# Softmax normalisation moved from the Vector engine to GpSimd, with paired reciprocals, and the routing and transpose steps rescheduled in the shared timeline

A Trainium2 kernel in raw Bass, reviewed for correctness before it was run.

## The reference

~~~python
import numpy as np
import jax
import jax.numpy as jnp
def _softmax(x, axis=-1):
    return jax.nn.softmax(x, axis=axis)
def _gelu(x):
    return jax.nn.gelu(x, approximate=True)
def _silu(x):
    return jax.nn.silu(x)
def _sigmoid(x):
    return jax.nn.sigmoid(x)
def _layernorm(x, axis=-1, eps=1e-05):
    m = jnp.mean(x, axis=axis, keepdims=True)
    v = jnp.var(x, axis=axis, keepdims=True)
    return (x - m) / jnp.sqrt(v + eps)
def _scatter_add(tgt, idx, src, axis=0):
    return tgt.at[idx].add(src)
def _segment_sum(src, seg, n):
    return jax.ops.segment_sum(src, seg, n)
kernel_name = 'mk_xattn_ffn_d1_seqx_r4_4917d7'
def setup_inputs(seed: int=0):
    np.random.seed(seed)
    _w = jnp.asarray
    def _rec_inputs():
        import jax
        import jax.numpy as jnp
        _rk = jax.random.key(seed)
        x = 7.22e-05 + 1 * jax.random.normal(jax.random.fold_in(_rk, 1), (16, 256, 256), jnp.float32)
        _lenS = 256 - jax.random.randint(jax.random.fold_in(_rk, 7), (16,), 0, max(1, 256 // 4) + 1, jnp.int32)
        _lenS2 = 256 - jax.random.randint(jax.random.fold_in(_rk, 8), (16,), 0, max(1, 256 // 4) + 1, jnp.int32)
        _ctx_768P = jax.random.normal(jax.random.fold_in(_rk, 11), (16, 16, 192), jnp.float32)
        _ctx_768c = jax.random.dirichlet(jax.random.fold_in(_rk, 511), 0.3 * jnp.ones((16,), jnp.float32), (16, 256))
        _ctx_768t = jnp.einsum('bsk,bkd->bsd', _ctx_768c, _ctx_768P)
        _ctx_768t = _ctx_768t * jax.lax.rsqrt(jnp.mean(jnp.square(_ctx_768t)) + 1e-12) * 0.953939
        ctx_768 = -0.000191848 + 0.999787 * (_ctx_768t + 0.3 * jax.random.normal(jax.random.fold_in(_rk, 611), (16, 256, 192), jnp.float32))
        return (x, ctx_768)
    x, ctx_768 = _rec_inputs()
    def _L0_xattn_setup():
        import jax, jax.numpy as jnp
        import numpy as np
        HEADS = 16
        DIM_HEAD = 64
        QUERY_DIM = 256
        CONTEXT_DIM = 192
        INNER = HEADS * DIM_HEAD
        SCALE = DIM_HEAD ** (-0.5)
        key = jax.random.key(seed)
        ks = jax.random.split(key, 7)
        B, Sq, Skv = (4, 512, 512)
        x = jax.random.normal(ks[0], (B, Sq, QUERY_DIM), dtype=jnp.float32)
        context = jax.random.normal(ks[1], (B, Skv, CONTEXT_DIM), dtype=jnp.float32)
        w_q = jax.random.normal(ks[2], (QUERY_DIM, INNER), dtype=jnp.float32) / np.sqrt(QUERY_DIM)
        w_k = jax.random.normal(ks[3], (CONTEXT_DIM, INNER), dtype=jnp.float32) / np.sqrt(CONTEXT_DIM)
        w_v = jax.random.normal(ks[4], (CONTEXT_DIM, INNER), dtype=jnp.float32) / np.sqrt(CONTEXT_DIM)
        w_o = jax.random.normal(ks[5], (INNER, QUERY_DIM), dtype=jnp.float32) / np.sqrt(INNER)
        b_o = jax.random.normal(ks[6], (QUERY_DIM,), dtype=jnp.float32) * 0.02
        return {'x': x, 'context': context, 'w_q': w_q, 'w_k': w_k, 'w_v': w_v, 'w_o': w_o, 'b_o': b_o}
    _L0_xattn_all = _L0_xattn_setup()
    _L0_xattn_in = {k: v for k, v in _L0_xattn_all.items() if k in ('w_q', 'w_k', 'w_v', 'w_o', 'b_o')}
    del _L0_xattn_all
    def _L0_ffn_setup():
        import math
        import jax, jax.numpy as jnp
        import numpy as np
        D_MODEL = 256
        D_HIDDEN = 1024
        N_EXPERTS = 8
        TOP_K = 2
        CAPACITY_FACTOR = 1.25
        key = jax.random.key(seed)
        ks = jax.random.split(key, 8)
        s = 0.02
        x = jax.random.normal(ks[0], (4, 512, D_MODEL), dtype=jnp.float32)
        router_w = jax.random.normal(ks[1], (D_MODEL, N_EXPERTS), dtype=jnp.float32) * s
        router_b = jnp.zeros((N_EXPERTS,), dtype=jnp.float32)
        w1 = jax.random.normal(ks[2], (N_EXPERTS, D_MODEL, D_HIDDEN), dtype=jnp.float32) * s
        b1 = jnp.zeros((N_EXPERTS, D_HIDDEN), dtype=jnp.float32)
        w2 = jax.random.normal(ks[3], (N_EXPERTS, D_HIDDEN, D_MODEL), dtype=jnp.float32) * s
        b2 = jnp.zeros((N_EXPERTS, D_MODEL), dtype=jnp.float32)
        return {'x': x, 'router_w': router_w, 'router_b': router_b, 'w1': w1, 'b1': b1, 'w2': w2, 'b2': b2}
    _L0_ffn_all = _L0_ffn_setup()
    _L0_ffn_in = {k: v for k, v in _L0_ffn_all.items() if k in ('router_w', 'router_b', 'w1', 'b1', 'w2', 'b2')}
    del _L0_ffn_all
    return {'x': x, 'ctx_768': ctx_768, 'L0_xattn_w_q': _L0_xattn_in['w_q'], 'L0_xattn_w_k': _L0_xattn_in['w_k'], 'L0_xattn_w_v': _L0_xattn_in['w_v'], 'L0_xattn_w_o': _L0_xattn_in['w_o'], 'L0_xattn_b_o': _L0_xattn_in['b_o'], 'L0_ffn_router_w': _L0_ffn_in['router_w'], 'L0_ffn_router_b': _L0_ffn_in['router_b'], 'L0_ffn_w1': _L0_ffn_in['w1'], 'L0_ffn_b1': _L0_ffn_in['b1'], 'L0_ffn_w2': _L0_ffn_in['w2'], 'L0_ffn_b2': _L0_ffn_in['b2']}
def reference(x, ctx_768, L0_xattn_w_q, L0_xattn_w_k, L0_xattn_w_v, L0_xattn_w_o, L0_xattn_b_o, L0_ffn_router_w, L0_ffn_router_b, L0_ffn_w1, L0_ffn_b1, L0_ffn_w2, L0_ffn_b2):
    import jax
    import jax.numpy as jnp
    def _L0_xattn_ref(x, context, w_q, w_k, w_v, w_o, b_o):
        import jax, jax.numpy as jnp
        import numpy as np
        HEADS = 16
        DIM_HEAD = 64
        QUERY_DIM = 256
        CONTEXT_DIM = 192
        INNER = HEADS * DIM_HEAD
        SCALE = DIM_HEAD ** (-0.5)
        B, Sq, _ = x.shape
        Skv = context.shape[1]
        q = (x @ w_q).reshape(B, Sq, HEADS, DIM_HEAD).transpose(0, 2, 1, 3)
        k = (context @ w_k).reshape(B, Skv, HEADS, DIM_HEAD).transpose(0, 2, 1, 3)
        v = (context @ w_v).reshape(B, Skv, HEADS, DIM_HEAD).transpose(0, 2, 1, 3)
        sim = jnp.einsum('bhid,bhjd->bhij', q, k) * SCALE
        attn = jax.nn.softmax(sim, axis=-1)
        out = jnp.einsum('bhij,bhjd->bhid', attn, v)
        out = out.transpose(0, 2, 1, 3).reshape(B, Sq, INNER)
        return out @ w_o + b_o
    def _L0_ffn_ref(x, router_w, router_b, w1, b1, w2, b2):
        import math
        import jax, jax.numpy as jnp
        import numpy as np
        D_MODEL = 256
        D_HIDDEN = 1024
        N_EXPERTS = 8
        TOP_K = 2
        CAPACITY_FACTOR = 1.25
        B, T, D = x.shape
        N = B * T
        E = N_EXPERTS
        capacity = max(1, math.ceil(N / E * CAPACITY_FACTOR))
        x_flat = x.reshape(N, D)
        logits = x_flat.astype(jnp.float32) @ router_w + router_b
        gates = jax.nn.softmax(logits, axis=-1)
        _, topk_idx = jax.lax.top_k(gates, TOP_K)
        expert_mask = jax.nn.one_hot(topk_idx, E, dtype=jnp.int32).sum(1)
        pos = jnp.cumsum(expert_mask, axis=0) - 1
        expert_mask = expert_mask * (pos < capacity)
        valid = expert_mask > 0
        pos_c = jnp.where(valid, pos, capacity)
        e_idx = jnp.broadcast_to(jnp.arange(E), (N, E))
        dispatched = x_flat[:, None, :] * valid[:, :, None].astype(x.dtype)
        buf = jnp.zeros((E, capacity + 1, D), x.dtype).at[e_idx.ravel(), pos_c.ravel()].add(dispatched.reshape(N * E, D))
        buf = buf[:, :capacity]
        h = jax.nn.gelu(jnp.einsum('ecd,edh->ech', buf, w1) + b1[:, None, :], approximate=False)
        out = jnp.einsum('ech,ehd->ecd', h, w2) + b2[:, None, :]
        pos_g = jnp.minimum(pos_c, capacity - 1)
        gathered = out[e_idx, pos_g]
        weights = (gates * valid).astype(x.dtype)
        y = jnp.einsum('ned,ne->nd', gathered, weights)
        return y.reshape(B, T, D)
    x = x + _L0_xattn_ref(_layernorm(x, axis=-1), ctx_768, L0_xattn_w_q, L0_xattn_w_k, L0_xattn_w_v, L0_xattn_w_o, L0_xattn_b_o)
    x = x + _L0_ffn_ref(_layernorm(x, axis=-1), L0_ffn_router_w, L0_ffn_router_b, L0_ffn_w1, L0_ffn_b1, L0_ffn_w2, L0_ffn_b2)
    return x
_drawn_inputs = setup_inputs
def setup_inputs(seed=0):
    import zlib
    import numpy as np
    out = dict(_drawn_inputs(seed))
    spreads = {'L0_ffn_router_b': (0.0, 0.522), 'L0_ffn_b1': (0.0, 0.8), 'L0_ffn_b2': (0.0, 0.451)}
    factors = {'L0_xattn_b_o': 3.004, 'L0_ffn_w1': 2.932, 'L0_ffn_w2': 2.731}
    for name, (base, spread) in spreads.items():
        noise = np.random.default_rng([zlib.crc32(name.encode()), seed]).standard_normal(out[name].shape)
        drawn = base * np.exp(spread * noise) if base else spread * noise
        out[name] = jnp.asarray(drawn.astype(out[name].dtype))
    for name, factor in factors.items():
        out[name] = (out[name] * factor).astype(out[name].dtype)
    return out
~~~

## The kernel before

This version passed the check below.

Parts that the change does not touch are left out, as marked.

~~~python
from contextlib import ExitStack
import concourse.bass as bass
from concourse import mybir
F32 = mybir.dt.float32
F32R = mybir.dt.float32r
BF16 = mybir.dt.bfloat16
I32 = mybir.dt.int32
ALU = mybir.AluOpType
ACT = mybir.ActivationFunctionType
AX = mybir.AxisListType
P = 128
B, S, D = 16, 256, 256
CD = 192
HD = 64
INNER = 1024
PAIRS = INNER // P
ST = S // P
DC = D // P
NE, HID = 8, 1024
HC = HID // P
N = B * S
CAP = -(-N * 5 // (NE * 4))
ET = CAP // P
EPS = 1e-5
SCALE = HD ** -0.5
BIG = 65536.0
ID, GATE = D, D + 1
ROW = D + 1 + NE
HALF = CAP // 2
PERIODS = B * PAIRS // 2
PER_B = PAIRS // 2
UNITS = 4
XRING = 4
TURNS = -(-ET // 2)
TURN_AFTER = (3, 5, 7)
WSPLITS = 4
SPLITS = [(0, 0), (1, 0), (2, 0), (0, 1), (1, 1), (2, 1), (3, 0), (3, 1)]
assert CAP == ET * P and CAP % 2 == 0 and HALF <= 512
def timeline():
    out = [("ln1_stats", 0), ("ctx", 0), ("split", 0), ("ln1", 0), ("split", 1), ("xt", 0), ("q", 0), ("k", 0),
           ("split", 2), ("split", 3)]
    for m in range(PERIODS + 2):
        b, r = divmod(m, PER_B)
        live, turned, more = m < PERIODS, 1 <= m < PERIODS + 1, m + 1 < PERIODS
        if live:
            out += [("scores", m), ("max", m), ("exp0", m), ("exp1", m), ("norm0", m)]
        if m >= 2:
            out += [("pv", m - 2)]
        if live:
            out += [("exp2", m), ("norm1", m)]
        if more:
            out += [("q", m + 1)]
        if turned:
            out += [("turn0", m - 1)]
        if live:
            out += [("exp3", m), ("norm2", m), ("norm3", m)]
        if more:
            out += [("k", m + 1)]
        if turned:
            out += [("turn1", m - 1)]
        out += {0: [("split", 4)], 1: [("split", 5)], 2: [("split", 6)], 3: [("split", 7)]}.get(m, [])
        if b + 1 < B:
            out += {0: [("ln1_stats", b + 1), ("ctx", b + 1)], 1: [("ln1", b + 1)]}.get(r, [])
        if b >= 2:
            out += {1: [("ln2", b - 2)], 2: [("x2t", b - 2)], 3: [("gate", b - 2), ("rank", b - 2)]}.get(r, [])
        if live:
            out += [("v", m)]
        if turned:
            out += [("turn2", m - 1)]
        if r == 1 and b + 1 < B:
            out += [("xt", b + 1)]
        if r == 2 and b >= 1:
            out += [("o", ST * (b - 1))]
        if r == 0 and 2 <= b < B:
            out += [("o", ST * (b - 2) + 1), ("ln2_stats", b - 2)]
        if r == 3 and b == B - 1:
            out += [("o", ST * (b - 1) + 1), ("ln2_stats", b - 1)]
        if b >= 2:
            out += {2: [("logits", b - 2)], 3: [("pos", b - 2), ("slot", b - 2)]}.get(r, [])
        if turned:
            out += [("turn3", m - 1)]
        if b >= 2 and r == 3:
            out += [("pick", b - 2)]
        if m == PERIODS:
            out += [("ln2", B - 2), ("x2t", B - 2), ("logits", B - 2), ("gate", B - 2), ("rank", B - 2)]
        if m == PERIODS + 1:
            out += [("pos", B - 2), ("slot", B - 2), ("pick", B - 2)]
    out = [step for at, step in enumerate(out) if step not in out[:at]]
    out += [("o", ST * B - 2), ("o", ST * B - 1)]
    out += [(stage, B - 1) for stage in ("ln2_stats", "ln2", "x2t", "logits", "gate", "rank", "pos", "slot", "pick")]
    return out
def w_piece(w, cut):
    n = w.shape[1] // (WSPLITS // 2)
    return w[:, cut * n:(cut + 1) * n, :]
TIMELINE = timeline()
WORK_BANKS = 3
WORKS = [(s, n) for s, n in TIMELINE if s in ("xt", "q", "k", "v", "pv", "o", "x2t", "logits", "pos")]
WORK_READ = {"xt": "xt_lo", "q": "q_lo", "k": "k_lo", "v": "v_sb", "pv": "a_lo", "o": "x2", "x2t": "x2t_sb",
             "logits": "biased", "pos": "slots"}
def build(nc, x, ctxt, wq, wk, wv, wo, bo, rw, rb, w1, b1, w2, b2, out):
    es = ExitStack()
    with es:
        sems = {}
        def sem(name):
            if name not in sems:
                sems[name] = es.enter_context(nc.semaphore("s_" + name))
            return sems[name]
        def sb(stack, name, shape, dt=F32):
            return stack.enter_context(nc.sbuf_tensor(name, [P, *shape], dt))
        psum = es.enter_context(nc.psum_tensor("psum", [P, 8, 512], F32))
        table = nc.dram_tensor("slot_table", [NE * CAP, ROW], F32, kind="Internal").ap()
        ident = sb(es, "ident", [P])
        b1t = sb(es, "b1t", [NE, HC])
        first = ExitStack()
        wqh, wql = (sb(first, n, [DC, INNER], F32R) for n in ("wqh", "wql"))
        wkh, wkl = (sb(first, n, [2, INNER], F32R) for n in ("wkh", "wkl"))
        wvh, wvl = (sb(first, n, [2, INNER], F32R) for n in ("wvh", "wvl"))
        rest = ExitStack()
        woh, wol = (sb(rest, n, [PAIRS, D], F32R) for n in ("woh", "wol"))
        xin = sb(rest, "xin", [XRING, ST, D])
        xn = sb(rest, "xn", [ST, D])
# ... lines 122 to 129 left out
        v = sb(rest, "v", [2, ST, INNER])
        prob = sb(rest, "prob", [2, UNITS, ST, S])
        probt = sb(rest, "probt", [2, UNITS, ST, S])
        early = ExitStack()
        sb(early, "before_wo", [PAIRS, S])
# ... lines 135 to 140 left out
        row = sb(rest, "row", [2, ST, ROW])
        x2t = sb(rest, "x2t", [DC, S])
        bo_all = sb(rest, "bo_all", [D])
        rwt = sb(rest, "rwt", [DC, NE])
# ... lines 145 to 152 left out
        dumpi = sb(rest, "dumpi", [ET], I32)
        negmax = sb(rest, "negmax", [2, UNITS, ST])
        total = sb(rest, "total", [2, UNITS, ST])
        invtot = sb(rest, "invtot", [2, UNITS, ST])
        stats = sb(rest, "stats", [ST, 6])
        mean_var = {n: sb(rest, n + "_mean_var", [ST, 2]) for n in ("ln1", "ln2")}
        rstd = {n: sb(rest, n + "_rstd", [ST]) for n in ("ln1", "ln2")}
        shifted, newton, power = (sb(rest, n, [ST]) for n in ("shifted", "newton", "power"))
        logit, lexp, gates = (sb(rest, n, [ST, NE]) for n in ("logit", "lexp", "gates"))
        lmax, lsum, linv = (sb(rest, n, [ST]) for n in ("lmax", "lsum", "linv"))
        above, equal = (sb(rest, n, [ST, NE, NE]) for n in ("above", "equal"))
        rank, slot, valid, lowkey, highkey = (sb(rest, n, [ST, NE])
                                              for n in ("rank", "slot", "valid", "lowkey", "highkey"))
        chosen = sb(rest, "chosen", [ST, NE], BF16)
# ... lines 167 to 287 left out
        def _(pool):
# ... lines 289 to 293 left out
            def link_as(name, ins):
                ins.then_inc(sem(name), 1)
                told[name] = told.get(name, 0) + 1
                pool.wait_ge(sem(name), told[name])
            told = {}
# ... lines 299 to 314 left out
            def inverse_root(which, n):
# ... lines 316 to 318 left out
                root = rstd[which][:, :]
                link(pool.tensor_scalar(shifted[:, :], mean_var[which][:, :, 1], EPS, None, ALU.add))
                link(pool.tensor_tensor(root, shifted[:, :], power[:, :], ALU.pow))
                link(pool.tensor_tensor(newton[:, :], root, root, ALU.mult))
                link(pool.tensor_tensor(newton[:, :], newton[:, :], shifted[:, :], ALU.mult))
                link(pool.tensor_scalar(newton[:, :], newton[:, :], -0.5, 1.5, ALU.mult, ALU.add))
                link_as(f"{which}_rstd", pool.tensor_tensor(root, root, newton[:, :], ALU.mult))
            def ln1(b):
                pool.wait_ge(sem("const_in"), 48)
                pool.wait_ge(sem("ln1"), b + 1)
                for t in range(ST):
                    link_as("residual", pool.tensor_tensor(xin[:, b % XRING, t, :], xin[:, b % XRING, t, :],
                                                           bo_all[:, :], ALU.add))
            def constants():
                link(pool.memset(upto[:, :], 1.0))
                link(pool.affine_select(out=upto[:, :], in_=upto[:, :], compare_op=ALU.is_ge, fill=0.0, base=0,
                                        pattern=[[1, P]], channel_multiplier=-1))
                link(pool.memset(ones[:, :], 1.0))
                link(pool.memset(before[:, :], 0.0))
                link(pool.memset(lower[:, :, :], 1.0))
                link(pool.affine_select(out=lower[:, :, :], in_=lower[:, :, :], compare_op=ALU.is_gt, fill=0.0,
                                        base=0, pattern=[[1, NE], [-1, NE]], channel_multiplier=0))
                link(pool.iota(slot0i[:, :], pattern=[[CAP, NE]], base=-1, channel_multiplier=0))
                link(pool.iota(dumpi[:, :], pattern=[[P, ET]], base=N, channel_multiplier=1))
                link(pool.iota(toki[:, :], pattern=[[P, ST]], base=0, channel_multiplier=1))
                link(pool.tensor_copy(slot0[:, :], slot0i[:, :]))
                link(pool.tensor_copy(tok[:, :], toki[:, :]))
                link(pool.memset(blank[:, :, :], 0.0))
                link_as("blank", pool.tensor_copy(blank[:, :, ID], dumpi[:, :]))
            def slots(b):
                if b == 0:
                    pool.wait_ge(sem("table_clear"), 16 * NE)
                pool.wait_ge(sem("picks"), b + 1)
                for k in range(2):
                    for t in range(ST):
                        pool.indirect_dma_start(
                            out=table, out_offset=bass.IndirectOffsetOnAxis(ap=picki[:, b % 2, k, t:t + 1], axis=0),
                            in_=row[:, b % 2, t, :], in_offset=None, bounds_check=NE * CAP - 1,
                            oob_is_err=False).then_inc(sem("scatter"), 16)
                pool.wait_ge(sem("scatter"), 16 * 2 * ST * (b + 1))
            did = set()
            for stage, n in TIMELINE:
                if stage == "ctx":
                    ctx(n)
                if stage in ("ln1_stats", "ln2_stats"):
                    inverse_root(stage[:3], n)
                if stage == "ln1":
                    if n == 1 and "c" not in did:
                        did.add("c")
                        constants()
                    ln1(n)
                if stage == "pick":
                    slots(n)
            all_stored(pool)
            for e in range(NE):
                pool.wait_ge(sem("rowi"), e + 1)
                if e >= 1:
                    pool.wait_ge(sem("added"), 16 * ET * e)
                for s in range(ET):
                    pool.wait_ge(sem("y"), ET * e + s + 1)
                    pool.indirect_dma_start(
                        out=out_rows, out_offset=bass.IndirectOffsetOnAxis(ap=rowi[:, e % 2, s:s + 1], axis=0),
                        in_=y[:, e % 2, s, :], in_offset=None, bounds_check=N + CAP - 1, oob_is_err=True,
                        compute_op=ALU.add).then_inc(sem("added"), 16)
        @block.tensor
        def _(pe):
            work = {w: n for n, w in enumerate(WORKS)}
            def bank(stage, n):
                at = work[stage, n]
                if at >= WORK_BANKS:
                    s, m = WORKS[at - WORK_BANKS]
                    pe.wait_ge(sem(WORK_READ[s]), m + 1)
                return psum[:, 5 + at % WORK_BANKS, :]
            def products(dst, terms):
                for j, (lhs, rhs) in enumerate(terms):
                    mm = pe.matmul(dst, lhs, rhs, start=(j == 0), stop=(j == len(terms) - 1))
                return mm
            def xt(b):
                dst = bank("xt", b)
                pe.wait_ge(sem("ln1"), b + 1)
                for k in range(DC):
                    for t in range(ST):
                        mm = pe.transpose(dst[:, k * S + t * P:k * S + (t + 1) * P],
                                          xn[:, t, k * P:(k + 1) * P], ident[:, :])
                mm.then_inc(sem("xt"), 1)
            def q(n):
                b, dst = n // 4, bank("q", n)
# ... lines 406 to 426 left out
            def v_(n):
                b, half, t = n // 4, n % 4 // 2, n % 2
                dst = bank("v", n)
                pe.wait_ge(sem("ctx"), b + 1)
                if n in (0, 2):
                    pe.wait_ge(sem("split_lo"), 3 if n == 0 else 6)
                cols, tt = slice(half * 512, half * 512 + 512), slice(t * P, (t + 1) * P)
                products(dst, [(c0h[:, b % 2, tt], wvh[:, 0, cols]), (c0l[:, b % 2, tt], wvh[:, 0, cols]),
                               (c0h[:, b % 2, tt], wvl[:, 0, cols]), (c1s[:, b % 2, tt], wvh[:, 1, cols]),
                               (c1s[:, b % 2, tt], wvl[:, 1, cols])]).then_inc(sem("v"), 1)
            def scores(m):
                pe.wait_ge(sem("q_lo"), m + 1)
                pe.wait_ge(sem("k_lo"), m + 1)
                terms = ((qh, kh), (qh, kl), (ql, kh))
                for cc in range(2):
                    if m >= 1:
                        pe.wait_ge(sem("exp"), UNITS * (m - 1) + 2 * (cc + 1))
                    for qb in range(ST):
                        cols = slice(qb * P, (qb + 1) * P)
                        for j, (a, w) in enumerate(terms):
                            for h in range(2):
# ... lines 448 to 450 left out
                                if qb == ST - 1 and j == len(terms) - 1:
                                    mm.then_inc(sem("scores"), 1)
            def turn(m, u):
                at = UNITS * m + u
                if at >= 1:
                    pe.wait_ge(sem("probt"), at)
                pe.wait_ge(sem("norm"), at + 1)
                for qb in range(ST):
                    for kb in range(ST):
# ... lines 460 to 462 left out
            def pv(m):
                b, c = divmod(2 * m, PAIRS)
                dst = bank("pv", m)
                pe.wait_ge(sem("v_sb"), 4 * b + (2 if c < PAIRS // 2 else 4))
                pe.wait_ge(sem("probt"), UNITS * (m + 1))
                for cc in range(2):
                    for kb in range(ST):
# ... lines 470 to 482 left out
            def x2t_(b):
                dst = bank("x2t", b)
                pe.wait_ge(sem("ln2"), b + 1)
                for k in range(DC):
                    for t in range(ST):
                        mm = pe.transpose(dst[:, k * S + t * P:k * S + (t + 1) * P],
                                          row[:, b % 2, t, k * P:(k + 1) * P], ident[:, :])
                mm.then_inc(sem("x2t"), 1)
            def logits(b):
                dst = bank("logits", b)
                pe.wait_ge(sem("x2t_sb"), b + 1)
                for t in range(ST):
                    mm = products(dst[:, t * NE:(t + 1) * NE],
                                  [(x2t[:, k, t * P:(t + 1) * P], rwt[:, k, :]) for k in range(DC)])
                mm.then_inc(sem("logits"), 1)
            def pos(b):
                dst = bank("pos", b)
                pe.wait_ge(sem("chosen"), b + 1)
                products(dst[:, 0:NE], [(upto[:, :], chosen[:, 0, :]), (ones[:, :], before[:, :])])
                products(dst[:, NE:2 * NE], [(upto[:, :], chosen[:, 1, :]), (ones[:, :], chosen[:, 0, :]),
                                             (ones[:, :], before[:, :])]).then_inc(sem("pos"), 1)
            pe.wait_ge(sem("ident"), 1)
            steps = dict(xt=xt, q=q, k=k, v=v_, scores=scores, pv=pv, o=o, x2t=x2t_, logits=logits, pos=pos,
# ... lines 506 to 561 left out
        def _(act):
            copy = lambda dst, src, **kw: act.activation(dst, src, ACT.Copy, **kw)
            def work_bank(stage, n):
                return psum[:, 5 + WORKS.index((stage, n)) % WORK_BANKS, :]
            def split(w):
                act.wait_ge(sem(f"w_in{w}"), 48 if SPLITS[w][0] in (1, 2) else 16)
                whole, head, _ = pieces(w)
                copy(head, whole).then_inc(sem("split_hi"), 1)
            def xt(b):
                act.wait_ge(sem("xt"), b + 1)
                if b >= 2:
                    act.wait_ge(sem("q"), 4 * (b - 1))
                copy(xth[:, b % 2, :, :], work_bank("xt", b).rearrange("p (k s) -> p k s", k=DC))\
                    .then_inc(sem("xt_hi"), 1)
            def q(n):
                act.wait_ge(sem("q"), n + 1)
                if n >= 2:
                    act.wait_ge(sem("scores"), 4 * (n - 1))
                copy(qh[:, n % 2, :, :], work_bank("q", n).rearrange("p (c s) -> p c s", c=2), scale=SCALE)\
                    .then_inc(sem("q_hi"), 1)
            def k(n):
                act.wait_ge(sem("k"), n + 1)
                if n >= 2:
                    act.wait_ge(sem("scores"), 4 * (n - 1))
                copy(kh[:, n % 2, :, :], work_bank("k", n).rearrange("p (c s) -> p c s", c=2))\
                    .then_inc(sem("k_hi"), 1)
            def v_(n):
# ... lines 589 to 592 left out
                if b >= 2:
                    act.wait_ge(sem("pv"), PER_B * (b - 1))
                copy(v[:, b % 2, t, half * 512:half * 512 + 512], work_bank("v", n)).then_inc(sem("v_sb"), 1)
            def exps(m, u):
                act.wait_ge(sem("max"), UNITS * m + u + 1)
                if m == 1 and u == 0:
                    act.wait_ge(sem("split_lo"), 3)
                if m >= 2:
                    act.wait_ge(sem("turn"), UNITS * (m - 2) + u + 1)
                for qb in range(ST):
                    last = act.activation(prob[:, m % 2, u, qb, :], psum[:, u, qb * S:(qb + 1) * S], ACT.Exp,
                                          bias=negmax[:, m % 2, u, qb:qb + 1],
                                          accum_out=total[:, m % 2, u, qb:qb + 1])
                last.then_inc(sem("exp"), 1)
            def turn(m, u):
                act.wait_ge(sem("turn"), UNITS * m + u + 1)
                if m == 1 and u == 0:
                    act.wait_ge(sem("split_lo"), 4)
# ... lines 611 to 623 left out
            def x2t_(b):
                act.wait_ge(sem("x2t"), b + 1)
                if b >= 1:
                    act.wait_ge(sem("logits"), b)
                copy(x2t[:, :, :], work_bank("x2t", b).rearrange("p (k s) -> p k s", k=DC))\
                    .then_inc(sem("x2t_sb"), 1)
            def gate(b):
                act.wait_ge(sem("shifted"), b + 1)
                act.activation(lexp[:, :, :], logit[:, :, :], ACT.Exp).then_inc(sem("gate_exp"), 1)
# ... lines 633 to 650 left out
            def turn_rows(e, u):
# ... lines 652 to 656 left out
                for kk in range(DC):
                    last = copy(bufh[:, e % 2, kk, s0 * P:s1 * P].rearrange("p (s c) -> p s c", c=P),
                                src[:, kk, 0:s1 - s0, :])
                last.then_inc(sem("buf_hi"), 1)
            act.wait_ge(sem("b1_in"), 16)
            act.wait_ge(sem("q"), PERIODS)
# ... lines 663 to 668 left out
            for e in range(NE):
                for j in range(HC):
# ... lines 671 to 674 left out
                    act.activation(hid[:, at % 2, :].rearrange("p (a s) -> p a s", a=2),
                                   psum[:, 2 * (at % 2):2 * (at % 2) + 2, 0:HALF], ACT.Gelu,
                                   bias=b1t[:, e, j:j + 1]).then_inc(sem("gelu"), 1)
                    if e + 1 < NE and j in TURN_AFTER:
                        turn_rows(e + 1, TURN_AFTER.index(j))
                if e + 1 < NE:
# ... lines 681 to 683 left out
        def _(dve):
            done = [0]
            def link(ins):
                done[0] += 1
                ins.then_inc(sem("dve"), 1)
                dve.wait_ge(sem("dve"), done[0])
            def work_bank(stage, n):
                return psum[:, 5 + WORKS.index((stage, n)) % WORK_BANKS, :]
            def rest_of(dst, whole, head):
                return dve.tensor_tensor(dst, whole, head.bitcast(F32), ALU.subtract)
            def ln_stats(which, n, src):
                if n >= 1:
                    dve.wait_ge(sem(f"{which}_rstd"), n)
                for t in range(ST):
                    last = dve.bn_stats(stats[:, t, :], src(t))
                link(last)
                for t in range(ST):
                    last = dve.bn_aggr(mean_var[which][:, t, :], stats[:, t, :])
                last.then_inc(sem(f"{which}_var"), 1)
            def ln_apply(which, n, src, dst):
                dve.wait_ge(sem(f"{which}_rstd"), n + 1)
                for t in range(ST):
                    last = dve.tensor_scalar(dst(t), src(t), mean_var[which][:, t, 0:1], rstd[which][:, t:t + 1],
                                             ALU.subtract, ALU.mult)
                last.then_inc(sem(which), 1)
            def split(w):
                dve.wait_ge(sem("split_hi"), w + 1)
                whole, head, rest_ = pieces(w)
                rest_of(rest_, whole, head).then_inc(sem("split_lo"), 1)
            def ln1_stats(b):
                dve.wait_ge(sem(f"x_in{b % XRING}"), 16 * (b // XRING + 1))
                ln_stats("ln1", b, lambda t: xin[:, b % XRING, t, :])
            def ln1(b):
                if b >= 1:
                    dve.wait_ge(sem("xt"), b)
                ln_apply("ln1", b, lambda t: xin[:, b % XRING, t, :], lambda t: xn[:, t, :])
            def xt(b):
                dve.wait_ge(sem("xt_hi"), b + 1)
                rest_of(xtl[:, b % 2, :, :], work_bank("xt", b).rearrange("p (k s) -> p k s", k=DC),
                        xth[:, b % 2, :, :]).then_inc(sem("xt_lo"), 1)
            def q(n):
                dve.wait_ge(sem("q_hi"), n + 1)
                dve.scalar_tensor_tensor(ql[:, n % 2, :, :], work_bank("q", n).rearrange("p (c s) -> p c s", c=2),
                                         SCALE, qh[:, n % 2, :, :].bitcast(F32), ALU.mult, ALU.subtract)\
                   .then_inc(sem("q_lo"), 1)
            def k(n):
                dve.wait_ge(sem("k_hi"), n + 1)
                rest_of(kl[:, n % 2, :, :], work_bank("k", n).rearrange("p (c s) -> p c s", c=2),
                        kh[:, n % 2, :, :]).then_inc(sem("k_lo"), 1)
            def maxima(m):
                for u in range(UNITS):
                    dve.wait_ge(sem("scores"), UNITS * m + u + 1)
                    dve.tensor_reduce(negmax[:, m % 2, u, :], psum[:, u, :].rearrange("p (q s) -> p q s", q=ST),
                                      AX.X, ALU.max, negate=True).then_inc(sem("max"), 1)
            def norm(m, u):
                dve.wait_ge(sem("exp"), UNITS * m + u + 1)
                link(dve.reciprocal(invtot[:, m % 2, u, :], total[:, m % 2, u, :]))
                for qb in range(ST):
                    last = dve.tensor_scalar(prob[:, m % 2, u, qb, :], prob[:, m % 2, u, qb, :],
                                             invtot[:, m % 2, u, qb:qb + 1], None, ALU.mult)
                last.then_inc(sem("norm"), 1)
            def pv(m):
                b, c = divmod(2 * m, PAIRS)
                dve.wait_ge(sem("a_hi"), m + 1)
                if m == PER_B:
                    dve.wait_ge(sem("table_clear"), 16 * NE)
                    dve.wait_ge(sem("spare_clear"), 16)
                rest_of(al[:, b % 2, c:c + 2, :], work_bank("pv", m).rearrange("p (c s) -> p c s", c=2),
                        ah[:, b % 2, c:c + 2, :]).then_inc(sem("a_lo"), 1)
            def o(n):
                b, t = divmod(n, ST)
                dve.wait_ge(sem("o"), n + 1)
                if t == 0:
                    dve.wait_ge(sem("residual"), ST * (b + 1))
                    if b >= 2:
                        dve.wait_ge(sem(f"x2_out{b % 2}"), 16 * (b // 2))
                dve.tensor_tensor(x2[:, b % 2, t, :], work_bank("o", n)[:, 0:D], xin[:, b % XRING, t, :], ALU.add)\
                   .then_inc(sem("x2"), 1)
            def ln2_stats(b):
                dve.wait_ge(sem("x2"), ST * (b + 1))
                ln_stats("ln2", b, lambda t: x2[:, b % 2, t, :])
            def ln2(b):
                if b >= 2:
                    dve.wait_ge(sem("scatter"), 16 * 2 * ST * (b - 1))
                ln_apply("ln2", b, lambda t: x2[:, b % 2, t, :], lambda t: row[:, b % 2, t, 0:D])
            def logits(b):
                dve.wait_ge(sem("logits"), b + 1)
                if b == 0:
                    dve.wait_ge(sem("const_in"), 48)
                dve.tensor_tensor(logit[:, :, :], work_bank("logits", b)[:, 0:ST * NE]
                                  .rearrange("p (t e) -> p t e", t=ST),
                                  rb_all[:, :].unsqueeze(1).to_broadcast([P, ST, NE]), ALU.add)\
                   .then_inc(sem("biased"), 1)
                dve.wait_ge(sem("biased"), b + 1)
                link(dve.tensor_reduce(lmax[:, :], logit[:, :, :], AX.X, ALU.max))
                dve.tensor_tensor(logit[:, :, :], logit[:, :, :], lmax[:, :].unsqueeze(2).to_broadcast([P, ST, NE]),
                                  ALU.subtract).then_inc(sem("shifted"), 1)
            def gate(b):
                dve.wait_ge(sem("gate_exp"), b + 1)
                link(dve.tensor_reduce(lsum[:, :], lexp[:, :, :], AX.X, ALU.add))
                link(dve.reciprocal(linv[:, :], lsum[:, :]))
                link(dve.tensor_tensor(gates[:, :, :], lexp[:, :, :],
                                       linv[:, :].unsqueeze(2).to_broadcast([P, ST, NE]), ALU.mult))
                shape = [P, ST, NE, NE]
                other = gates[:, :, :].unsqueeze(2).to_broadcast(shape)
                own = gates[:, :, :].unsqueeze(3).to_broadcast(shape)
                for t in range(ST):
                    dve.tensor_tensor(above[:, t], other[:, t], own[:, t], ALU.is_gt)
                    last = dve.tensor_tensor(equal[:, t], other[:, t], own[:, t], ALU.is_equal)
                last.then_inc(sem("compared"), 1)
            def rank_(b):
                shape = [P, ST, NE, NE]
                dve.wait_ge(sem("compared"), b + 1)
                link(dve.tensor_tensor(equal[:, :, :, :], equal[:, :, :, :],
                                       lower[:, :, :].unsqueeze(1).to_broadcast(shape), ALU.mult))
                link(dve.tensor_tensor(above[:, :, :, :], above[:, :, :, :], equal[:, :, :, :], ALU.add))
                link(dve.tensor_reduce(rank[:, :, :], above[:, :, :, :], AX.X, ALU.add))
                dve.tensor_scalar(chosen[:, :, :], rank[:, :, :], 2.0, None, ALU.is_lt).then_inc(sem("chosen"), 1)
            def slot_(b):
                dve.wait_ge(sem("pos"), b + 1)
                count = work_bank("pos", b)[:, 0:ST * NE].rearrange("p (t e) -> p t e", t=ST)
                dve.tensor_tensor(slot[:, :, :], count, slot0[:, :].unsqueeze(1).to_broadcast([P, ST, NE]), ALU.add)
                dve.scalar_tensor_tensor(valid[:, :, :], count, float(CAP), chosen[:, :, :], ALU.is_le, ALU.mult)\
                   .then_inc(sem("slots"), 1)
                dve.wait_ge(sem("slots"), b + 1)
                for t in range(ST):
                    link(dve.tensor_tensor(before[:, :], before[:, :], chosen[:, t, :], ALU.add))
                dve.tensor_tensor(row[:, b % 2, :, GATE:ROW], gates[:, :, :], valid[:, :, :], ALU.mult)
                dve.tensor_scalar(row[:, b % 2, :, ID], tok[:, :], float(b * S), None, ALU.add)
                dve.scalar_tensor_tensor(lowkey[:, :, :], slot[:, :, :], -BIG, valid[:, :, :], ALU.add, ALU.mult)
                dve.scalar_tensor_tensor(highkey[:, :, :], slot[:, :, :], 1.0, valid[:, :, :], ALU.add, ALU.mult)\
                   .then_inc(sem("keys"), 1)
            def pick_(b):
                dve.wait_ge(sem("keys"), b + 1)
                if b >= 2:
                    dve.wait_ge(sem("scatter"), 16 * 2 * ST * (b - 1))
                dve.tensor_reduce(pick[:, 0, :], lowkey[:, :, :], AX.X, ALU.min)
                link(dve.tensor_reduce(pick[:, 1, :], highkey[:, :, :], AX.X, ALU.max))
                dve.tensor_scalar(pick[:, 0, :], pick[:, 0, :], BIG, None, ALU.add)
                link(dve.tensor_scalar(pick[:, 1, :], pick[:, 1, :], -1.0, None, ALU.add))
                link(dve.tensor_tensor(same[:, 0, :], pick[:, 1, :], pick[:, 0, :], ALU.is_le))
                link(dve.scalar_tensor_tensor(pick[:, 1, :], same[:, 0, :], BIG, pick[:, 1, :], ALU.mult, ALU.add))
                dve.tensor_copy(picki[:, b % 2, :, :], pick[:, :, :]).then_inc(sem("picks"), 1)
            steps = dict(split=split, ln1=ln1, xt=xt, q=q, k=k, max=maxima, pv=pv, o=o,
                         norm0=lambda m: norm(m, 0), norm1=lambda m: norm(m, 1), norm2=lambda m: norm(m, 2),
                         norm3=lambda m: norm(m, 3),
                         ln1_stats=ln1_stats, ln2_stats=ln2_stats, ln2=ln2, logits=logits, gate=gate, rank=rank_, slot=slot_, pick=pick_)
            for stage, n in TIMELINE:
                if stage in steps:
                    steps[stage](n)
            def split_w(e, piece):
                r, part, cut = e % 2, *divmod(piece, WSPLITS // 2)
                dve.wait_ge(sem("wsplit_hi"), WSPLITS * e + piece + 1)
                rest_of(w_piece((w1l, w2l)[part][r], cut), w_piece((w1r, w2r)[part], cut),
                        w_piece((w1h, w2h)[part][r], cut)).then_inc(sem("wsplit_lo"), 1)
            def turn_rows(e, u):
                at, s0, s1 = TURNS * e + u, 2 * u, min(2 * u + 2, ET)
                dve.wait_ge(sem("buf_hi"), at + 1)
                src = psum[:, 6 + at % 2, :].rearrange("p (s k c) -> p k s c", k=DC, c=P)
                for kk in range(DC):
                    part = lambda a: a[:, e % 2, kk, s0 * P:s1 * P].rearrange("p (s c) -> p s c", c=P)
                    last = rest_of(part(bufl), src[:, kk, 0:s1 - s0, :], part(bufh))
                last.then_inc(sem("buf_lo"), 1)
            def row_numbers(e):
                dve.wait_ge(sem(f"rows_in{e % 2}"), 16 * (e // 2 + 1))
                if e >= 2:
                    dve.wait_ge(sem("added"), 16 * ET * (e - 1))
                dve.tensor_copy(rowi[:, e % 2, :], rows[:, e % 2, :, ID]).then_inc(sem("rowi"), 1)
            def split_hid(at):
                j = at % HC
                dve.wait_ge(sem("gelu"), at + 1)
                if j == 0 and at:
                    dve.wait_ge(sem("down"), ET * (at // HC))
                dve.tensor_copy(hidh[:, j, :], hid[:, at % 2, :]).then_inc(sem("hid_hi"), 1)
                dve.wait_ge(sem("hid_hi"), at + 1)
                rest_of(hidl[:, j, :], hid[:, at % 2, :], hidh[:, j, :]).then_inc(sem("hid_lo"), 1)
            def weigh(e, s):
                dve.wait_ge(sem("down"), ET * e + s + 1)
                if e >= 2 and s == 0:
                    dve.wait_ge(sem("added"), 16 * ET * (e - 1))
                link(dve.tensor_tensor(y[:, e % 2, s, :], psum[:, 4 + (ET * e + s) % 2, 0:D], b2_all[:, e, :], ALU.add))
                dve.tensor_scalar(y[:, e % 2, s, :], y[:, e % 2, s, :], rows[:, e % 2, s, GATE + e:GATE + e + 1],
                                  None, ALU.mult).then_inc(sem("y"), 1)
            for piece in range(WSPLITS):
                split_w(0, piece)
            for u in range(TURNS):
                turn_rows(0, u)
            for e in range(NE):
                for j in range(HC):
                    split_hid(HC * e + j)
                    if e + 1 < NE and j in TURN_AFTER:
                        turn_rows(e + 1, TURN_AFTER.index(j))
                row_numbers(e)
                if e == 0:
                    dve.wait_ge(sem("b2_in"), 16)
                for s in range(ET):
                    if e + 1 < NE and s < WSPLITS:
                        split_w(e + 1, s)
                    weigh(e, s)
def kernel(x, ctx_768, L0_xattn_w_q, L0_xattn_w_k, L0_xattn_w_v, L0_xattn_w_o, L0_xattn_b_o,
# ... lines 884 to 897 left out
    for name, a in ins.items():
        a = np.ascontiguousarray(a)
        arrays[f"in_{name}"] = a
        args.append(nc.dram_tensor(f"in_{name}", a.shape, F32, kind="ExternalInput").ap())
    args.append(nc.dram_tensor("out_rows", (N + CAP, D), F32, kind="ExternalOutput").ap())
# ... lines 903 to 906 left out
~~~

## The change

The change takes the in-place scaling of the softmax probabilities off the busy Vector engine and gives it to GpSimd. The Vector engine keeps only two reciprocals per period, each covering two units, and hands them over through a new semaphore `inv`. The position, slot and pick steps of a batch move into the first period of the next batch, and the `xt` transpose moves one period later, to spread the work more evenly. The list is now built without duplicates, and an assertion replaces the pass that removed them.

~~~diff
--- before.py
+++ after.py
@@ -42,53 +42,56 @@
     for m in range(PERIODS + 2):
         b, r = divmod(m, PER_B)
         live, turned, more = m < PERIODS, 1 <= m < PERIODS + 1, m + 1 < PERIODS
         if live:
-            out += [("scores", m), ("max", m), ("exp0", m), ("exp1", m), ("norm0", m)]
+            out += [("scores", m), ("max", m), ("exp0", m), ("exp1", m), ("inv0", m), ("norm0", m), ("norm1", m)]
         if m >= 2:
             out += [("pv", m - 2)]
         if live:
-            out += [("exp2", m), ("norm1", m)]
+            out += [("exp2", m)]
         if more:
             out += [("q", m + 1)]
         if turned:
             out += [("turn0", m - 1)]
         if live:
-            out += [("exp3", m), ("norm2", m), ("norm3", m)]
+            out += [("exp3", m), ("inv1", m), ("norm2", m), ("norm3", m)]
+        if r == 0 and 3 <= b < B:
+            out += [("pos", b - 3), ("slot", b - 3)]
         if more:
             out += [("k", m + 1)]
         if turned:
             out += [("turn1", m - 1)]
         out += {0: [("split", 4)], 1: [("split", 5)], 2: [("split", 6)], 3: [("split", 7)]}.get(m, [])
+        if r == 0 and 3 <= b < B:
+            out += [("pick", b - 3)]
         if b + 1 < B:
             out += {0: [("ln1_stats", b + 1), ("ctx", b + 1)], 1: [("ln1", b + 1)]}.get(r, [])
-        if b >= 2:
+        if 2 <= b < B:
             out += {1: [("ln2", b - 2)], 2: [("x2t", b - 2)], 3: [("gate", b - 2), ("rank", b - 2)]}.get(r, [])
+        if r == 2 and b + 1 < B:
+            out += [("xt", b + 1)]
         if live:
             out += [("v", m)]
         if turned:
             out += [("turn2", m - 1)]
-        if r == 1 and b + 1 < B:
-            out += [("xt", b + 1)]
-        if r == 2 and b >= 1:
+        if r == 2 and 1 <= b < B:
             out += [("o", ST * (b - 1))]
         if r == 0 and 2 <= b < B:
             out += [("o", ST * (b - 2) + 1), ("ln2_stats", b - 2)]
         if r == 3 and b == B - 1:
             out += [("o", ST * (b - 1) + 1), ("ln2_stats", b - 1)]
-        if b >= 2:
-            out += {2: [("logits", b - 2)], 3: [("pos", b - 2), ("slot", b - 2)]}.get(r, [])
+        if r == 2 and 2 <= b < B:
+            out += [("logits", b - 2)]
         if turned:
             out += [("turn3", m - 1)]
-        if b >= 2 and r == 3:
-            out += [("pick", b - 2)]
         if m == PERIODS:
-            out += [("ln2", B - 2), ("x2t", B - 2), ("logits", B - 2), ("gate", B - 2), ("rank", B - 2)]
+            out += [("pos", B - 3), ("slot", B - 3), ("pick", B - 3), ("ln2", B - 2), ("x2t", B - 2),
+                    ("logits", B - 2), ("gate", B - 2), ("rank", B - 2)]
         if m == PERIODS + 1:
             out += [("pos", B - 2), ("slot", B - 2), ("pick", B - 2)]
-    out = [step for at, step in enumerate(out) if step not in out[:at]]
     out += [("o", ST * B - 2), ("o", ST * B - 1)]
     out += [(stage, B - 1) for stage in ("ln2_stats", "ln2", "x2t", "logits", "gate", "rank", "pos", "slot", "pick")]
+    assert len(set(out)) == len(out)
     return out
 def w_piece(w, cut):
     n = w.shape[1] // (WSPLITS // 2)
     return w[:, cut * n:(cut + 1) * n, :]
@@ -355,8 +358,14 @@
                             out=table, out_offset=bass.IndirectOffsetOnAxis(ap=picki[:, b % 2, k, t:t + 1], axis=0),
                             in_=row[:, b % 2, t, :], in_offset=None, bounds_check=NE * CAP - 1,
                             oob_is_err=False).then_inc(sem("scatter"), 16)
                 pool.wait_ge(sem("scatter"), 16 * 2 * ST * (b + 1))
+            def norm(m, u):
+                pool.wait_ge(sem("inv"), 2 * m + u // 2 + 1)
+                for qb in range(ST):
+                    last = pool.tensor_scalar(prob[:, m % 2, u, qb, :], prob[:, m % 2, u, qb, :],
+                                              invtot[:, m % 2, u, qb:qb + 1], None, ALU.mult)
+                last.then_inc(sem("norm"), 1)
             did = set()
             for stage, n in TIMELINE:
                 if stage == "ctx":
                     ctx(n)
@@ -368,8 +377,10 @@
                         constants()
                     ln1(n)
                 if stage == "pick":
                     slots(n)
+                if stage in ("norm0", "norm1", "norm2", "norm3"):
+                    norm(n, int(stage[4:]))
             all_stored(pool)
             for e in range(NE):
                 pool.wait_ge(sem("rowi"), e + 1)
                 if e >= 1:
@@ -734,15 +745,14 @@
                 for u in range(UNITS):
                     dve.wait_ge(sem("scores"), UNITS * m + u + 1)
                     dve.tensor_reduce(negmax[:, m % 2, u, :], psum[:, u, :].rearrange("p (q s) -> p q s", q=ST),
                                       AX.X, ALU.max, negate=True).then_inc(sem("max"), 1)
-            def norm(m, u):
-                dve.wait_ge(sem("exp"), UNITS * m + u + 1)
-                link(dve.reciprocal(invtot[:, m % 2, u, :], total[:, m % 2, u, :]))
-                for qb in range(ST):
-                    last = dve.tensor_scalar(prob[:, m % 2, u, qb, :], prob[:, m % 2, u, qb, :],
-                                             invtot[:, m % 2, u, qb:qb + 1], None, ALU.mult)
-                last.then_inc(sem("norm"), 1)
+            def inverse(m, half):
+                dve.wait_ge(sem("exp"), UNITS * m + 2 * (half + 1))
+                if m >= 2:
+                    dve.wait_ge(sem("norm"), UNITS * (m - 2) + 2 * (half + 1))
+                dve.reciprocal(invtot[:, m % 2, 2 * half:2 * half + 2, :], total[:, m % 2, 2 * half:2 * half + 2, :])\
+                   .then_inc(sem("inv"), 1)
             def pv(m):
                 b, c = divmod(2 * m, PAIRS)
                 dve.wait_ge(sem("a_hi"), m + 1)
                 if m == PER_B:
@@ -824,10 +834,9 @@
                 link(dve.tensor_tensor(same[:, 0, :], pick[:, 1, :], pick[:, 0, :], ALU.is_le))
                 link(dve.scalar_tensor_tensor(pick[:, 1, :], same[:, 0, :], BIG, pick[:, 1, :], ALU.mult, ALU.add))
                 dve.tensor_copy(picki[:, b % 2, :, :], pick[:, :, :]).then_inc(sem("picks"), 1)
             steps = dict(split=split, ln1=ln1, xt=xt, q=q, k=k, max=maxima, pv=pv, o=o,
-                         norm0=lambda m: norm(m, 0), norm1=lambda m: norm(m, 1), norm2=lambda m: norm(m, 2),
-                         norm3=lambda m: norm(m, 3),
+                         inv0=lambda m: inverse(m, 0), inv1=lambda m: inverse(m, 1),
                          ln1_stats=ln1_stats, ln2_stats=ln2_stats, ln2=ln2, logits=logits, gate=gate, rank=rank_, slot=slot_, pick=pick_)
             for stage, n in TIMELINE:
                 if stage in steps:
                     steps[stage](n)
~~~

## The check

The check is the build for the chip, then a run in the instruction-level simulator with its race detector on. The run must end, and the outputs must be finite and agree with the reference within bounds. The ways it can end:

A. it passes
B. a data race: two accesses to the same memory (SBUF, PSUM or DRAM) that nothing orders, a PSUM bank conflict among them
C. a semaphore race: a wait that different increments can meet, or an increment or clear that is not ordered with a wait and can change what the wait sees
D. deadlock or hang: instructions wait on each other for ever, whether the build finds the cycle, the simulator stops, or the run times out
E. NaN or inf turns up in an output or on the way
F. wrong values: finite, but they differ from the reference by more than the check allows
G. a read of memory that was never written or still holds another tile's data, or an access out of bounds
H. the build refuses the kernel: no space, an operand or instruction that the hardware rules do not allow, or a check of the builder such as low-precision accumulation
I. the chip stops the program with an error

## The review, before the run

**Timeline completeness.** `PERIODS` is 64 and `PER_B` is 4.
- `pos`/`slot`/`pick` cover 0..12 from `r == 0 and 3 <= b < B`, 13 at m=64, 14 at m=65 and 15 in the tail.
- `ln2`, `x2t`, `logits`, `gate` and `rank` cover 0..13 in the loop, then 14 and 15.
- `o` covers evens 0..28, odds 1..27, then 29, 30 and 31. `xt` covers 0 and 1..15.
- There is no duplicate, so `assert len(set(out)) == len(out)` holds, and no step is lost.

**`prob`.** ACT writes it in `exps`, Pool scales it, and PE reads it in `turn`.
- ACT to Pool: DVE waits `exp >= 4m + 2(half+1)` before the reciprocal, and Pool waits `inv >= 2m + u//2 + 1`. Units 0 and 1 need 2m+1; units 2 and 3 need 2m+2. These match the two increments per period.
- Pool to PE: `pe.wait_ge(sem("norm"), at + 1)`, with Pool incrementing once per unit in order. Only the second `tensor_scalar` carries the increment. That relies on in-order completion, as DVE's old `norm` did; each Q7 core finishes its share of the first instruction before the second.
- Reuse at m+2: ACT waits `turn >= 4(m-2)+u+1`, which follows PE's wait on `norm`.
- `prob` parity 1 at m=1 has an extra ACT wait, `split_lo >= 3`. Pool inherits it through exp and inv.

**`invtot` and `total`.** DVE rewrites `invtot[m%2, half]` after `norm >= 4(m-2)+2(half+1)`, so Pool's reads are done. ACT rewrites `total` after `turn(m-2,u)`, which follows norm, then inv, then the reciprocal's read. Both chains close.

**`negmax`.** `scores(m)` waits on exps of m-1, so dropping DVE's old per-unit exp wait loses nothing.

**Routing state.**
- `rank(j)` runs at m=4j+11, `slot(j)` and `pick(j)` at 4j+12, and `rank(j+1)` at 4j+15. The single copies of `gates`, `chosen`, `valid` and the keys are therefore consumed before rewriting.
- `before` is updated in `slot(j)` behind `link`, ahead of the `chosen` increment that `pos(j+1)` waits for.
- At m=64, `slot 13` precedes `gate 14`.
- `ln2(14)` waits for scatter 64·13, reached by `pick(12)` at m=60. `row` and `picki` keep their parity guards.

**Work banks.** PE, ACT and DVE all index the same `WORKS`, so the new order is consistent. At r=0 the order is pv, q, pos, k, v, o; `o` reuses the bank of `pos` and waits `slots`. At r=2 `logits` reuses that of `xt` and waits `xt_lo`. Every such reader stands earlier in the timeline.

**`xt`.** `xt(b+1)` at m=4b+2 still precedes `q(4b+4)`, issued at 4b+3. `ln1(b+1)` is at 4b+1.

**Deadlock.** Pool now has attention work behind `ctx`, `inverse_root`, `ln1` and `slots`. Each visible wait there refers to an earlier step or a DMA. `inverse(m)` waits on norms of m-2. `constants()` now follows `norm3(1)`, but `split 5` comes after it, so no new weight load is required before `blank`. DVE first uses `lower` at m=11, after `o(2)` waited for `residual >= 4`, which follows `constants()`.

**Operands and numerics.** Pool touches only SBUF here, with a float32 `[P,1]` scalar. The arithmetic is the same reciprocal and multiply. One more semaphore is used, of the 256 on the core, of which some are reserved.

**Least trusted place.** Pool's single queue now lies on the attention path, and the DMA issuing order and the Pool `ctx` body are not shown. A deadlock would follow, for example, if `const_in` or `ctx_in` for batch 1 were issued only after a step that needs `norm` of period 1. The earlier version needed those loads at nearly the same points. Phase-two reuse of `prob` memory must also follow Pool's last norm; PE's turn, `pv` and `o` chain supplies that order.

Chances: A 0.86, B 0.05, C 0.01, D 0.04, E 0.005, F 0.01, G 0.005, H 0.015, I 0.005.

Forecast: A

## The result

The version passed the check. It also gave the right result on a Trainium2 chip.

## An earlier try

An earlier version of this change failed with a data race:

~~~text
RaceCondition: Serialization hazard (Pool instruction with Q7 core 4 reading SBUF partitions 64-79 then Pool instruction with Q7 core 0 reading SBUF partitions 64-79): the earlier instruction completes at semaphore $128 >= 64 and engine Pool has only waited for $128 >= 0 when the current instruction issues; two Q7 cores both reading, or both writing, the same 16 SBUF partitions at the same time can corrupt data and hang the Pool engine (seen on trn2 hardware). Make the Pool engine wait for the earlier instruction's completion before it issues the current one.
Earlier instruction:
I-602 :  PL DMACopy out=[dt.float32@slot_table_set:[[265, 5120], [1, 265]]] in=[dt.float32@row_set+265:[[1060, 128], [1, 265]], dt.int32@picki_set+3:[[8, 128], [1, 1]], R[Pool_val_5119_600]] queue=qPoolDynamic mode=Copy oob_is_err=False cce_op=AluOpType.bypass single_packet=False ant_dge_precooked=False  update:S[s_scatter]+=16
Current instruction:
I-622 :  PL TensorCopy wait:S[s_pool]>=61 out=[dt.float32r@c1t_set+16384:[[256, 64], [1, 256]]] in=[dt.float32@c1_set+32768:[[512, 64], [1, 256]]]  update:S[s_pool]++1
~~~

From that version to this one:

~~~diff
--- before.py
+++ after.py
@@ -352,18 +352,19 @@
                 if b == 0:
                     pool.wait_ge(sem("table_clear"), 16 * NE)
                 pool.wait_ge(sem("picks"), b + 1)
                 for k in range(2):
                     for t in range(ST):
                         pool.indirect_dma_start(
                             out=table, out_offset=bass.IndirectOffsetOnAxis(ap=picki[:, b % 2, k, t:t + 1], axis=0),
                             in_=row[:, b % 2, t, :], in_offset=None, bounds_check=NE * CAP - 1,
                             oob_is_err=False).then_inc(sem("scatter"), 16)
+                pool.wait_ge(sem("scatter"), 16 * 2 * ST * (b + 1))
             def norm(m, u):
                 pool.wait_ge(sem("inv"), 2 * m + u // 2 + 1)
                 for qb in range(ST):
                     last = pool.tensor_scalar(prob[:, m % 2, u, qb, :], prob[:, m % 2, u, qb, :],
                                               invtot[:, m % 2, u, qb:qb + 1], None, ALU.mult)
                 last.then_inc(sem("norm"), 1)
             did = set()
             for stage, n in TIMELINE:
                 if stage == "ctx":
~~~

## Which parts matter

Each of these was run through the same check:

- the change without its part at lines 46 to 46 (from `out += [("scores", m), ("max", m), ("exp0", m), ("exp1", m), ("norm0",`) of the kernel before: read memory that it had not written, or went out of bounds ("RuntimeError: Attempt to read data for sbuf tensor invtot (id: 55) accessed memory that's uninitialized")
- the change without its part at lines 359 to 372 (from `did = set()`) of the kernel before: deadlocked ("DeadlockException: Deadlock detected! / simulate(): machine quiescent with 23 timeline(s) still parked — deadlock: /   core 0 I-10916: parked on SemWait { wait: SyncWait { sync_type: semaphore, id: 155, ant_name: Some("s_turn"), wait_mode: sem_ge_imm, wait_value: Some(1), wait_reg: None }, receive_overhead_ns: 8 }")
- the change without its part at lines 738 to 829 (from `def norm(m, u):`) of the kernel before: deadlocked ("DeadlockException: Deadlock detected! / simulate(): machine quiescent with 25 timeline(s) still parked — deadlock: /   core 0 I-11703: parked on SemWait { wait: SyncWait { sync_type: semaphore, id: 179, ant_name: Some("s_max"), wait_mode: sem_ge_imm, wait_value: Some(9), wait_reg: None }, receive_overhead_ns: 4 }")

## Why

**The reciprocal hand-over.** ACT writes `total`, DVE inverts it and Pool scales `prob`. DVE waits `exp >= 4m + 2(half+1)`, so both units of a half are ready. Pool waits `pool.wait_ge(sem("inv"), 2 * m + u // 2 + 1)`, and DVE increments `inv` twice a period.

The count says how many halves are done, not which half. The run without the change at line 46 shows this. That list has neither `inv0` nor `norm1`, so `inv1` of period 0 makes the first increment after writing units 2 and 3. `norm0` of period 0 then passes `inv >= 1` and reads unit 0 of `invtot`, which was never written. The tool stopped on exactly that tensor. The placing of `inv0` before `inv1` in the timeline is what makes the count meaningful.

**Scaling before the transposes.** PE's `turn` waits `pe.wait_ge(sem("norm"), at + 1)`, and Pool increments `norm` once a unit, in unit order. In the run without the Pool part, the first PE `turn` waits for `norm >= 1` and no code increments it. ACT's later `turn` of period 0 then waits for `turn >= 1`, the value in the message.

**Pool as a single queue.** In the run without the DVE part, Pool's first norm waits for `inv >= 1`, which nothing increments. `inverse_root` for batch 1 stands behind it on Pool. DVE's `ln1(1)`, in period 1, waits for `ln1_rstd >= 2` and so never reaches `max(2)`. ACT's `exps(2, 0)` waits for `max >= 9`, as the message prints. In the complete version `inv0` stands before `norm0` in the list, and none of the visible waits closes a cycle.

**Pool against Pool.** This is where an earlier try failed. That try lacked `pool.wait_ge(sem("scatter"), 16 * 2 * ST * (b + 1))` at the end of `slots`. The kernel before has this wait. The new timeline puts `pick(0)` at period 12, followed by `ln1_stats(4)` and `ctx(4)`; the old one had `pick(0)` at the end of period 11, and on Pool the same two steps followed it. The fourth scatter of batch 0 brings `scatter` to 4 × 16 = 64, the value in the report. The later `TensorCopy` starts at partition 32768 / 512 = 64. The tool assigns partitions 64-79 to core 0 for that copy and to core 4 for the DMA. The flagged accesses are both reads, of different tensors, and the report still calls it a hazard. With the wait, Pool has seen 64 before it goes on.

The norms cover all 128 partitions, and their two instructions a unit divide the cores alike. The increment on the second also covers the first, since each Q7 core finishes its share of the first before the second. Between a norm and `ctx` of a first period stands `inverse_root`, whose steps are linked.

**Reuse.** DVE's extra wait on `norm` of period m-2 guards `invtot`. The code already implies it: `exps(m, u)` waits for `turn` of m-2, and that `turn` waits for `norm`. Running without it alone was not run. `total` and `prob` are protected by the same chain.

**What is not settled.** The moved `pos`, `slot`, `pick` and `xt` steps were not run apart. The bodies of `ctx` and of Pool's `link` are left out above, so the exact wait between a norm and the half-partition copy in `ctx` rests on the pass.

## On a chip

The version gave the right result on a Trainium2 chip. The Trainium skill's GPSIMD Engine Reference says consecutive Pool instructions are not a barrier between cores. A right result on the chip does not by itself rule out a rare overlap; the race detector, whose report in the earlier try names the Q7 cores and the missing wait, is the stronger evidence here.

## The review in hindsight

The forecast was right. The steps that decided it were the `inv` and `norm` counts, the reuse chains for `prob`, `invtot` and `total`, and the check that no step of the timeline is lost or doubled.

There is one real gap. The review treated Pool as one in-order queue and applied the per-core view only inside `norm`. It never asked whether a Pool instruction could meet an earlier Pool instruction whose cores divide the partitions differently. The wait on `scatter` at the end of `slots` was the line holding that apart, and the review never quoted it. The new timeline, like the old one, places `ctx(4)` shortly after `pick(0)` on Pool, so the pair was visible from the step order. That one of its copies starts at partition 64 stands in a left-out body and is known only from the earlier try's report. The review named the deadlock risk of Pool's queue as least trusted, while the earlier try failed with a data race.

## What to carry to other kernels

When work moves onto GpSimd, or a wait in its queue is dropped, list the neighbouring Pool instructions, DMAs issued from Pool included, and check whether they divide the partitions among the cores alike. Where they do not, find the wait on the earlier one's completion; here two reads of different tensors were enough for a hazard. When one semaphore counts several halves, check that the order of the increments matches the order in which consumers read the halves. When an engine gains waits, look at what else stands behind them in its queue.
